# A change to a kernel

A Trainium2 kernel in raw Bass. Each change is traced through the code before it is run; then its result is given, and at the end why.

## The inputs

The reference program's inputs, by name, type and shape:

~~~text
x: float32 [32, 128, 128]
ctx_1024: float32 [32, 128, 128]
L0_attn_ddlerp_w: float32 [128, 128]
L0_attn_mix_r: float32 [128]
L0_attn_mix_k: float32 [128]
L0_attn_mix_v: float32 [128]
L0_attn_mix_g: float32 [128]
L0_attn_mix_w: float32 [128]
L0_attn_r_w: float32 [128, 128]
L0_attn_k_w: float32 [128, 128]
L0_attn_v_w: float32 [128, 128]
L0_attn_g_w: float32 [128, 128]
L0_attn_w_w: float32 [128, 128]
L0_attn_out_w: float32 [128, 128]
L0_attn_gn_weight: float32 [128]
L0_attn_gn_bias: float32 [128]
L0_xattn_wq_w: float32 [128, 1024]
L0_xattn_wq_b: float32 [1024]
L0_xattn_wk_w: float32 [128, 1024]
L0_xattn_wk_b: float32 [1024]
L0_xattn_wv_w: float32 [128, 1024]
L0_xattn_wv_b: float32 [1024]
L0_xattn_mk: float32 [1, 128, 1024]
L0_xattn_mv: float32 [1, 128, 1024]
L0_xattn_wo_w: float32 [1024, 128]
L0_xattn_wo_b: float32 [128]
L0_ffn_router_w: float32 [8, 128]
L0_ffn_w1: float32 [8, 512, 128]
L0_ffn_b1: float32 [8, 512]
L0_ffn_w2: float32 [8, 128, 512]
L0_ffn_b2: float32 [8, 128]
L1_attn_mask: int32 [2, 256]
L1_attn_Wq: float32 [128, 128]
L1_attn_Wk: float32 [128, 128]
L1_attn_Wv: float32 [128, 128]
L1_attn_gq: float32 [8]
L1_attn_bq: float32 [8]
L1_attn_gk: float32 [8]
L1_attn_bk: float32 [8]
L1_attn_Wo: float32 [128, 128]
L1_attn_bo: float32 [128]
L1_xattn_W_proj: float32 [128, 128]
L1_xattn_b_proj: float32 [128]
L1_ffn_weight: float32 [128, 128]
L1_ffn_bias: float32 [128]
L1_ffn_delta_w: float32 [128, 4]
L1_ffn_delta_act: float32 [1]
~~~

## The kernel

This version passes the check below. Parts that the changes do not touch are left out, as marked.

~~~python
from contextlib import ExitStack
import concourse.bass as bass
from concourse import mybir
F32 = mybir.dt.float32
F32R = mybir.dt.float32r
BF16 = mybir.dt.bfloat16
U32 = mybir.dt.uint32
I32 = mybir.dt.int32
ALU = mybir.AluOpType
ACT = mybir.ActivationFunctionType
AX = mybir.AxisListType
D = 128
T = 128
SEQS = 32
GS = 4
GROUPS = SEQS // GS
N = GS * T
H = 16
DH = D // H
# ... lines 20 to 33 left out
def bcast(ap, axis, n):
    shape = list(ap.shape)
    shape.insert(axis, n)
    return ap.unsqueeze(axis).to_broadcast(shape)
CAP = SEQS * T + T
TILES = 2 * SEQS * T // T + E - 1
ROWS = E * CAP + (TILES + 2) * T
ROUNDS = SEQS * T // T
LOADS, STORES = 6, 4
# ... lines 43 to 49 stand in the diff
BLOCKS = [("self", 0), ("self", 1)]
for _g in range(GROUPS - 2):
    BLOCKS += [("local", _g), ("self", _g + 2)]
BLOCKS += [("local", GROUPS - 2), ("local", GROUPS - 1)]
SELF_AT = [8 * BLOCKS.index(("self", _g)) for _g in range(GROUPS)]
LOCAL_AT = [8 * BLOCKS.index(("local", _g)) for _g in range(GROUPS)]
UNITS_H = 8 * len(BLOCKS)
SELF = {"load": -44, **{f"gather{k}": 2 * k - 48 for k in range(2 * GS)},
        "sum0": -40, "sum1": -38, "sum2": -30, "sum3": -29, "stat0": -28, "stat1": -27, "nm": -26, "xn0": -26, "xn1": -26,
        "dxt": -25, "bias": -25, "qk0": -24, "qk1": -23, "qk2": -22, "qk3": -21, "square": -21, "v": -19, "reduce": -20,
        "guess": -18, "inv0": -18, "inv1": -16, "inv2": -15, "kn": -14, "qn": -13,
        "qp": None, "kt0": -13, "qt0": -12, "kt1": -11, "kt2": -7, "qt2": -6, "qt1": -5, "kt3": -2, "qt3": -1}
SELF_BY_SLOT = {
    1: {"load": None, **{f"gather{k}": None for k in range(2 * GS)},
        "sum0": None, "sum1": None, "sum2": None, "sum3": 0, "stat0": 0, "stat1": 0, "nm": 1, "xn0": 1, "xn1": 1,
        "dxt": 2, "bias": 7, "qk0": None, "qk1": None, "qk2": None, "qk3": None, "qp": 2, "square": 2, "v": 3,
# ... lines 66 to 97 left out
def group_at(slot, offset):
    g, r = divmod(slot - offset, SLOTS)
    return g if r == 0 and 0 <= g < GROUPS else None
# ... lines 101 to 132 left out
                order[name, g] = len(order)
    return order
SEMS = (
    "ld_w", "ld_a", "ld_b", "ld_m", "in_ya0", "in_ya1", "in_ya2", "in_ya3",
    "dve", "su_half", "su_set", "su_act", "su_dve", "su_pe",
# ... lines 138 to 144 stand in the diff
    "m_tab", "m_zd", "in_m0", "in_m1", "in_m2", "in_m3", "in_m4", "in_m5",
    "st_m0", "st_m1", "st_m2", "st_m3",
    "m_xt", "m_xc", "m_w", "m_up", "m_ht", "m_dn", "m_y", "m_fr", "m_fr_read",
    "m_pad", "in_g",
    "h7", "h7_read", "in_ctk0", "in_ctk1",
# ... lines 150 to 157 left out
def decoder(nc, d):
    ctx = ExitStack()
    with ctx:
        S = {n: ctx.enter_context(nc.semaphore(n)) for n in SEMS}
        P = ctx.enter_context(nc.psum_tensor("P", [128, 8, 512], F32))
# ... lines 163 to 167 left out
        ident = sb("ident", [128, 128])
# ... lines 169 to 202 left out
        def link(eng, ins):
            dve_steps[0] += 1
            ins.then_inc(S["dve"], 1)
            eng.wait_ge(S["dve"], dve_steps[0])
# ... lines 207 to 211 left out
        def b3(t):
            return t.rearrange("p (b t) -> p b t", b=GS)
        def quantise_parts(eng, dst, src, n, factor, scratch, small):
# ... lines 215 to 219 left out
            def scale():
# ... lines 221 to 259 left out
        def ln_tails(dve, k, seqs, src, dst, rs_sem, rs_count, done):
            dve.wait_ge(S[rs_sem], rs_count)
            for b in seqs:
                nc.vector.tensor_scalar(dst[:, b, :], src[:, b, :], mvs[:, k, b, 0:1], rstd[:, k, b:b + 1],
                                        ALU.subtract, ALU.mult).then_inc(S[done], 1)
# ... lines 265 to 277 left out
        def inv_sqrt_step(dve, v, y, t, done=None):
            link(dve, nc.vector.scalar_tensor_tensor(out=t, in0=y, scalar=-0.5, in1=y,
                                                     op0=ALU.mult, op1=ALU.mult))
            link(dve, nc.vector.tensor_tensor(t, t, v, ALU.mult))
            m = nc.vector.scalar_tensor_tensor(out=y, in0=t, scalar=1.5, in1=y, op0=ALU.add, op1=ALU.mult)
            if done:
                m.then_inc(S[done], 1)
            else:
                link(dve, m)
        def load(eng, loads, sem):
            with nc.allow_non_contiguous_dma(reason="weights, once"):
                for dst, src in loads:
                    eng.dma_start(dst[tuple(slice(None) for _ in dst.shape)], src).then_inc(S[sem], 16)
        kv_qk = ctx.enter_context(nc.sbuf_tensor("kv_qk", [128, E * F], F32, side="right"))
# ... lines 292 to 300 left out
        def gates(dve, g, half_tanh):
# ... lines 302 to 305 left out
            link(dve, nc.vector.tensor_tensor(pos[:, :, :], pos[:, :, :], bcast(slot[:, 0, here], 2, E), ALU.is_equal))
            link(dve, nc.vector.tensor_tensor(gated[:, :, :], gate[:, :, :], pos[:, :, :], ALU.mult))
            link(dve, nc.vector.tensor_reduce(gate_a[:, here], gated[:, :, :], AX.X, ALU.add))
            link(dve, nc.vector.tensor_tensor(gated[:, :, :], gate[:, :, :], gated[:, :, :], ALU.subtract))
            link(dve, nc.vector.tensor_reduce(gate_b[:, here], gated[:, :, :], AX.X, ALU.add))
        def first_phase():
            own = ExitStack()
            def sb1(name, shape, dt=F32):
                return own.enter_context(nc.sbuf_tensor(name, shape, dt))
            tri = sb1("tri", [128, 128], BF16)
            ones = sb1("ones", [128, 128], BF16)
# ... lines 317 to 324 stand in the diff
            bqk = sb1("bqk", [128, 2, 8])
            bqs = sb1("bqs", [128, 8])
            bv = sb1("bv", [128, H * DK])
            mv = sb1("mv", [128, H * DK])
            wo = sb1("wo", [128, 8, 128])
            rw = sb1("rw", [128, E])
            dlt = sb1("dlt", [128, 5])
            pol = sb1("pol", [128, 5])
# ... lines 333 to 335 left out
            V = sb1("V", [128, GS, H * DK])
            KV = kv_qk.rearrange("p (j n) -> p j n", n=N)
            R8 = r8_w1.rearrange("p (j n) -> p j n", n=N)
            pr = sb1("pr", [128, 3, 1024])
            ptS = sb1("ptS", [128, 2, 1024])
            aoT = sb1("aoT", [128, GS, 8, T])
            lerp = mixing[:, 0:3 * N].rearrange("p (k n) -> p k n", n=N)
            th, dif, now_less, r_out, v_out, kk, dec, gs = [mixing[:, k * N:(k + 1) * N] for k in range(3, 11)]
            XS = mixing[:, 11 * N:].rearrange("p (b t) -> p b t", b=GS)
            tT = sb1("tT", [128, N])
            hn = sb1("hn", [128, 4, 64])
            x1 = sb1("x1", [128, GS, 128])
            xb = sb1("xb", [128, 3, GS, 128])
            xn = sb1("xn", [128, GS, 128])
            xTb = sb1("xTb", [128, N])
            ctP = sb1("ctP", [128, 2, N])
            lg = sb1("lg", [128, GS, E])
            lgsum = sb1("lgsum", [128, GS])
# ... lines 354 to 365 stand in the diff
            def filled(name, g):
                return b7[name, g] + 1
            def rows_of(g, b):
                if g == GROUPS - 1:
                    return mixing[:, (8 + b) * 128:(9 + b) * 128]
                return xnC[:, b, :]
            loads_0 = [
# ... lines 373 to 379 stand in the diff
            ]
            loads_b = [
                (wk, d["wk"]), (wq, d["wq"]), (wv, d["wv"]), (bv, bcast(d["bv"], 0, 128)),
                (mkT, d["mkT"].rearrange("(c p) m -> p c m", p=128)),
                (mv, d["mv"]), (wo, d["wo"].rearrange("(c p) n -> p c n", p=128)),
                (mask8, d["mask8"]), (tri8, bcast(d["tri8"], 0, 128)),
# ... lines 386 to 392 left out
            def qk_chunk(s):
                g, k = divmod(s + 8, SLOTS)
                return (g, 2 * (k // 4) + k % 2, k % 4 < 2) if 0 <= g < GROUPS else None
# ... lines 396 to 416 left out
            def sync_program(sp):
# ... lines 418 to 420 left out
                for s in range(FIRST, LAST):
# ... lines 422 to 427 left out
                    if g is not None:
                        sp.wait_ge(S["b7_read"], filled("v", g))
# ... lines 430 to 433 left out
                    if g is not None:
                        sp.wait_ge(S["b7_read"], filled("r", g))
# ... lines 436 to 439 left out
                        if g:
                            sp.wait_ge(S["a_scan"], DH * g - 2)
                        sp.dma_start(KV[:, 0:4, :], repeated("scr_v", 0)).then_inc(S["rep_v0"], 16)
                    g = group_at(s, -33)
                    if g is not None:
                        sp.wait_ge(S["st_r"], 16 * g + 16)
                        if g:
                            sp.wait_ge(S["a_kr"], DH * g - 4)
                        sp.dma_start(R8[:, 0:4, :], repeated("scr_r", 0)).then_inc(S["rep_r0"], 16)
                    g = group_at(s, -30)
                    if g is not None:
                        if g:
                            sp.wait_ge(S["b7"], filled("o", g - 1))
                        sp.dma_start(KV[:, 4:8, :], repeated("scr_v", 4)).then_inc(S["rep_v1"], 16)
# ... lines 454 to 460 stand in the diff
                        if g >= 3:
                            sp.wait_ge(S["st_x"], 16 * (g - 2))
                            sp.wait_ge(S["c_xn"], GS * (g - 2))
                        sp.dma_start(xb[:, g % 3, :, :], d["x"][rows(g)].rearrange("b t c -> t b c"))\
# ... lines 465 to 479 left out
                    if s == UNITS - 40:
                        sp.wait_ge(S["m_pad"], 1)
                        with nc.allow_non_contiguous_dma(reason="weights, once"):
                            for j in range(4):
                                sp.dma_start(gbs[32 * j:32 * j + DH, 0:4],
# ... lines 485 to 491 stand in the diff
                          .then_inc(S["ld_m"], 16)
                        with nc.allow_non_contiguous_dma(reason="weights, once"):
                            for c in range(FC):
                                sp.dma_start(mixing[:, 0:E * D].rearrange("p (e c) -> p e c", c=D)[:, :, c],
# ... lines 496 to 504 left out
                sp.wait_ge(S["st_x"], 16 * GROUPS)
            def pool_program(pool):
                nc.gpsimd.memset(zero[:, :], 0.0)
                nc.gpsimd.memset(gbs[:, :], 0.0).then_inc(S["m_pad"], 1)
                for s in range(FIRST, LAST + 16):
                    for j in range(DH if s > 0 else 0):
                        g = group_at(s, -30 + 2 * j)
                        if g is not None:
                            pool.wait_ge(S["b_nd"], s)
                            pool.wait_ge(S["a_scan"], DH * g + j + 1)
                            pool.wait_ge(S[f"rep_r{j // 4}"], 16 * g + 16)
                            nc.gpsimd.tensor_tensor(KV[:, j, :], KV[:, j, :], R8[:, j, :], ALU.mult).then_inc(S["a_kr"], 1)
                        g = group_at(s, -31 + 2 * j)
                        if g is not None:
                            pool.wait_ge(S["b_nd"], s)
                            pool.wait_ge(S["b7_read"], filled("k", g))
                            pool.wait_ge(S[f"rep_v{j // 4}"], 16 * g + 16)
                            nc.gpsimd.tensor_tensor(KV[:, j, :], KV[:, j, :], kk[:, :], ALU.mult).then_inc(S["a_kv"], 1)
                    g = group_at(s, -41)
                    if g is not None and s > 0:
                        pool.wait_ge(S["a_dif"], 3 * g + 1)
                        pool.wait_ge(S["a_fac"], g + 1)
                        nc.gpsimd.tensor_tensor(dif[:, :], dif[:, :], th[:, :], ALU.mult).then_inc(S["a_dif"], 1)
                        pool.wait_ge(S["a_dif"], 3 * g + 2)
                        nc.gpsimd.tensor_tensor(b3(now_less[:, :]), XS[:, :, 1:T + 1], b3(dif[:, :]), ALU.subtract)\
                          .then_inc(S["a_dif"], 1)
# ... lines 531 to 537 left out
                    if g is not None:
                        pool.wait_ge(S["b_xn"], GS * g + GS)
                        nc.gpsimd.tensor_tensor(xb[:, g % 3, :, :], xb[:, g % 3, :, :], bcast(bias4[:, 0, :], 1, GS),
                                                ALU.add).then_inc(S["a_xb"], 1)
# ... lines 542 to 563 left out
            def tensor_program(pe):
                n_q = n_k = n_v = n_wo = 0
                def bank7_free(name, g):
                    if b7[name, g]:
                        pe.wait_ge(S["b7_read"], b7[name, g])
# ... lines 569 to 571 left out
                def transposed(src):
                    for b in range(GS):
                        m = nc.tensor.transpose(bank7[:, b * T:(b + 1) * T], src[:, b * T:(b + 1) * T], ident[:, :])
                    m.then_inc(S["b7"], 1)
# ... lines 576 to 578 left out
                for s in range(FIRST, LAST):
                    if s == -23:
                        pe.wait_ge(S["su_dve"], 1)
                        nc.tensor.transpose(P[:, 5, 0:128], wfq, ident[:, :]).then_inc(S["su_pe"], 1)
# ... lines 583 to 616 left out
                    g = group_at(s, BANK7["norm"])
                    if g is not None:
                        bank7_free("norm", g)
                        pe.wait_ge(S["a_xn"], GS * g + GS)
                        transposed(flat(xn[:, :, :]))
                    g = group_at(s, BANK7["dd"])
                    if g is not None:
                        bank7_free("dd", g)
                        nc.tensor.matmul(bank7, wA[:, 0, :], XS[:, :, 0:T], start=True, stop=True)\
                          .then_inc(S["b7"], 1)
                    for k, (name, home) in enumerate((("r", 0), ("v", 1), ("k", 2), ("w", 0))):
                        g = group_at(s, BANK7[name])
                        if g is not None:
                            bank7_free(name, g)
                            pe.wait_ge(S["a_lerp"], 5 * g + k + 1)
                            nc.tensor.matmul(bank7, wA[:, 1 + k, :], lerp[:, home, :], start=True, stop=True)\
                              .then_inc(S["b7"], 1)
                    g = group_at(s, BANK7["g"])
# ... lines 635 to 657 stand in the diff
                        m.then_inc(S["b7"], 1)
                    g = group_at(s, BANK7["xt"])
                    if g is not None:
                        bank7_free("xt", g)
                        pe.wait_ge(S["b_xn"], GS * g + GS)
                        transposed(flat(xn[:, :, :]))
                    chain = chain_at(s, "cxt")
                    if chain:
                        c, g, lo, hi = chain
                        bank7_free("cxt", c)
                        pe.wait_ge(S["c_xn"], GS * g + hi)
                        for b in range(lo, hi):
                            m = nc.tensor.transpose(bank7[:, b * T:(b + 1) * T], rows_of(g, b), ident[:, :])
                        m.then_inc(S["b7"], 1)
                    chain = chain_at(s, "lg")
                    if chain:
                        c, g, lo, hi = chain
                        bank7_free("lg", c)
# ... lines 676 to 678 left out
                        m.then_inc(S["b7"], 1)
                    chain = chain_at(s, "cum")
                    if chain:
# ... lines 682 to 692 left out
                        m.then_inc(S["b7"], 1)
                    done = max(0, min(i + 1, UNITS))
                    chunk = qk_chunk(s)
                    if chunk:
# ... lines 697 to 704 left out
                        else:
                            pe.wait_ge(S["b7_read"], filled("xt", g))
# ... lines 707 to 750 left out
            def scalar_program(act):
                act.wait_ge(S["su_half"], 1)
                nc.scalar.activation(rs[:, 0, 0:GS], mhalf[:, :], ACT.Tanh)
                def got(name, g):
                    act.wait_ge(S["b7"], filled(name, g))
                for s in range(FIRST, LAST):
# ... lines 757 to 779 left out
                    if s == -43:
                        act.wait_ge(S["ld_a"], 16 * len(loads_a))
                        nc.scalar.mul(bqs[:, :], bqk[:, 0, :], DK ** -0.5)
                        nc.scalar.activation(pol[:, :], dlt[:, :], ACT.Tanh, scale=4.0).then_inc(S["su_act"], 1)
# ... lines 784 to 798 left out
                    if g is not None:
# ... lines 800 to 802 left out
                        else:
                            act.wait_ge(S["a_dif"], 3 * g)
                        nc.scalar.copy(XS[:, :, 1:T + 1], b3(bank7)).then_inc(S["b7_read"], 1)
                    g = group_at(s, BANK7["dd"])
                    if g is not None:
                        got("dd", g)
                        if g > 1:
                            act.wait_ge(S["a_silu"], g - 1)
                        nc.scalar.activation(th[:, :], bank7, ACT.Tanh).then_inc(S["b7_read"], 1)
                        act.wait_ge(S["b7_read"], filled("dd", g))
                        nc.scalar.activation(th[:, :], th[:, :], ACT.Tanh, scale=0.5).then_inc(S["a_th"], 1)
                    for name, dst, sem, count in (("r", r_out, "st_r", 16), ("v", v_out, "st_v", 16),
                                                  ("k", kk, "a_kv", DH)):
                        g = group_at(s, BANK7[name])
                        if g is not None:
                            got(name, g)
                            if g:
                                act.wait_ge(S[sem], count * g)
                            nc.scalar.copy(dst[:, :], bank7).then_inc(S["b7_read"], 1)
                    g = group_at(s, BANK7["w"])
                    if g is not None:
                        got("w", g)
                        if g:
                            act.wait_ge(S["a_scan"], DH * g)
                        nc.scalar.activation(dec[:, :], bank7, ACT.Tanh, scale=0.5).then_inc(S["b7_read"], 1)
                    g = group_at(s, BANK7["g"])
                    if g is not None:
                        got("g", g)
                        act.wait_ge(S["a_dif"], 3 * g + 5 if g + 1 < GROUPS else 3 * g + 3)
                        if g:
# ... lines 833 to 843 stand in the diff
                        got("cxt", c)
                        nc.scalar.copy(tT[:, lo * T:hi * T], bank7[:, lo * T:hi * T]).then_inc(S["b7_read"], 1)
                    chain = chain_at(s, "tanh")
                    if chain:
                        c, g, lo, hi = chain
# ... lines 849 to 851 left out
                    if chunk:
                        g, c, keys = chunk
                        if keys:
                            act.wait_ge(S["b_kp"], 8 * g + c + 1)
                            nc.scalar.activation(KT[:, c, 0:N], P[:, 3, :], ACT.Identity, bias=bqk[:, 1, c:c + 1])\
                              .then_inc(S["b_k"], 1)
                        else:
                            act.wait_ge(S["b_qp"], 8 * g + c + 1)
                            nc.scalar.activation(QT[:, c, :], P[:, 3, :], ACT.Identity, bias=bqs[:, c:c + 1],
# ... lines 861 to 866 stand in the diff
                w3 = wD[:, 0:256].rearrange("p (g c) -> p g c", c=DH)
                link(dve, nc.vector.tensor_reduce(hm, w3, AX.X, ALU.add))
                link(dve, nc.vector.tensor_scalar(hm, hm, 1.0 / DH, None, ALU.mult))
                link(dve, nc.vector.tensor_tensor(w3, w3, bcast(hm, 2, DH), ALU.subtract))
                link(dve, nc.vector.tensor_scalar(dlt[:, :], pol[:, :], 0.5 * LN2, None, ALU.mult))
# ... lines 872 to 877 left out
                scale, scaled, spacing, rounding = quantise_parts(dve, wfq.unsqueeze(1), wf.unsqueeze(1), 1,
                                                                  sfac[:, 0:4], qs, small)
                scale()
                scaled()
                spacing()
                rounding().then_inc(S["su_dve"], 1)
            def vector_program(dve):
# ... lines 885 to 891 left out
                n3 = [hn[:, k, :].rearrange("p (b g) -> p b g", b=GS) for k in range(3)]
                o4 = on.rearrange("p (b g c) -> p b g c", b=GS, c=DH)
                q4 = sq.rearrange("p (b g c) -> p b g c", b=GS, c=DH)
                def scan(s, late):
                    for j in range(DH):
                        g = group_at(s, -31 + 2 * j)
                        if g is not None and (s > 0 and s % SLOTS in (3, 5)) == late:
                            dve.wait_ge(S["a_kv"], DH * g + j + 1)
                            nc.vector.tensor_tensor_scan(KV[:, j, :], dec[:, :], KV[:, j, :], 0.0, ALU.mult, ALU.add)\
                              .then_inc(S["a_scan"], 1)
                for s in range(FIRST, LAST):
# ... lines 903 to 912 left out
                    if chunk:
# ... lines 914 to 916 left out
                        dve.wait_ge(S["a_xb"], g + 1)
# ... lines 918 to 933 left out
                    if chain:
                        c, g, lo, hi = chain
                        dve.wait_ge(S["b7"], filled("cum", c))
# ... lines 937 to 939 left out
                        nc.vector.tensor_tensor(base[:, :], base[:, :], bank7[:, GS * E:GS * E + E], ALU.add)\
                          .then_inc(S["b7_read"], 1)
                        dve.wait_ge(S["b7_read"], filled("cum", c))
                    scan(s - 1, True)
                    if 0 <= s < UNITS:
# ... lines 945 to 947 left out
                        nc.vector.tensor_reduce(nm[:, s % 3, 0:4].rearrange("p (a h) -> p a h", a=2),
                                                scores(s).rearrange("p a (h k) -> p a h k", k=KEYS),
                                                AX.X, ALU.max, negate=True).then_inc(S["b_max"], 1)
                    g = group_at(s, -53)
                    if g is not None:
                        dve.wait_ge(S["in_x1"], 16 * g + 16)
                        ln_heads(dve, 0, ALL, x1, "a_mv")
                        ln_eps(dve, 0, 0, GS, "a_mv", GS * g + GS, "a_ve")
                    g = group_at(s, -50)
                    if g is not None:
# ... lines 958 to 968 stand in the diff
                    g = group_at(s, -41)
                    if g is not None and s <= 0:
                        dve.wait_ge(S["a_fac"], g + 1)
                        nc.vector.tensor_tensor(dif[:, :], dif[:, :], th[:, :], ALU.mult).then_inc(S["a_dif"], 1)
                        dve.wait_ge(S["a_dif"], 3 * g + 2)
                        nc.vector.tensor_tensor(b3(now_less[:, :]), XS[:, :, 1:T + 1], b3(dif[:, :]), ALU.subtract)\
                          .then_inc(S["a_dif"], 1)
                    for i, (offset, home) in enumerate(((-39, 0), (-38, 1), (-34, 2), (-33, 0), (-32, 1))):
                        g = group_at(s, offset)
                        if g is not None:
                            dve.wait_ge(S["a_dif"], 3 * g + 3)
                            if i < 3 and g:
                                dve.wait_ge(S["b7"], filled("g", g - 1))
                            elif i >= 3:
                                dve.wait_ge(S["b7"], filled("rv"[i - 3], g))
                            nc.vector.scalar_tensor_tensor(out=lerp[:, home, :], in0=dif[:, :], scalar=mix[:, i:i + 1],
                                                           in1=now_less[:, :], op0=ALU.mult, op1=ALU.add)\
                              .then_inc(S["a_lerp"], 1)
# ... lines 987 to 989 left out
                    if g is not None:
                        dve.wait_ge(S["b7_read"], filled("w", g))
                        link(dve, nc.vector.tensor_scalar(dec[:, :], dec[:, :], 0.5 * EXP_MHALF, 0.5 * EXP_MHALF,
                                                          ALU.mult, ALU.add))
                        nc.vector.memset(b3(dec[:, :])[:, :, 0:1], 0.0).then_inc(S["a_dec"], 1)
                        dve.wait_ge(S["a_dec"], g + 1)
# ... lines 996 to 1027 stand in the diff
                        dve.wait_ge(S["in_xb"], 16 * g + 16)
                        dve.wait_ge(S["b7"], filled("out", g))
                        nc.vector.tensor_tensor(home, home, b3(bank7), ALU.add).then_inc(S["b7_read"], 1)
                        dve.wait_ge(S["b7_read"], filled("out", g))
                        ln_heads(dve, 1, ALL, home, "b_mv")
                        ln_eps(dve, 1, 0, GS, "b_mv", GS * g + GS, "b_ve")
                    g = group_at(s, -8)
                    if g is not None:
                        if g + 2 < GROUPS:
                            dve.wait_ge(S["b7"], filled("norm", g + 2))
                        else:
                            dve.wait_ge(S["b7"], filled("xt", g - 1))
# ... lines 1040 to 1049 left out
                    if chain:
# ... lines 1051 to 1054 left out
                        for b in range(lo, hi):
                            nc.vector.tensor_scalar(rows_of(g, b), xb[:, g % 3, b, :], mvs[:, 2, b, 0:1], rstd[:, 2, b:b + 1],
                                                    ALU.subtract, ALU.mult).then_inc(S["c_xn"], 1)
                    chain = chain_at(s, "order")
                    if chain:
                        c, g, lo, hi = chain
                        dve.wait_ge(S["b7_read"], filled("lg", c))
# ... lines 1062 to 1113 left out
                    for j in range(DH):
                        g = group_at(s, -31 + 2 * j)
                        if g is not None and s <= 0:
                            dve.wait_ge(S["b7_read"], filled("k", g))
                            dve.wait_ge(S[f"rep_v{j // 4}"], 16 * g + 16)
                            nc.vector.tensor_tensor(KV[:, j, :], KV[:, j, :], kk[:, :], ALU.mult).then_inc(S["a_kv"], 1)
                    scan(s, False)
                    for j in range(DH):
                        g = group_at(s, -30 + 2 * j)
                        if g is not None and s <= 0:
                            dve.wait_ge(S["a_scan"], DH * g + j + 1)
                            dve.wait_ge(S[f"rep_r{j // 4}"], 16 * g + 16)
                            nc.vector.tensor_tensor(KV[:, j, :], KV[:, j, :], R8[:, j, :], ALU.mult).then_inc(S["a_kr"], 1)
                        if g is not None and j:
                            dve.wait_ge(S["a_kr"], DH * g + j + 1)
                            m = nc.vector.tensor_tensor(KV[:, j, :], KV[:, j - 1, :], KV[:, j, :], ALU.add)
                            if j == DH - 1:
                                m.then_inc(S["a_o"], 1)
# ... lines 1132 to 1134 left out
                    if chain:
                        c, g, lo, hi = chain
                        dve.wait_ge(S["b7"], filled("lg", c))
                        nc.vector.tensor_copy(lg[:, lo:hi, :], bank7[:, lo * E:hi * E].rearrange("p (b e) -> p b e", e=E))\
                          .then_inc(S["b7_read"], 1)
# ... lines 1140 to 1149 left out
        def second_phase(homes):
# ... lines 1151 to 1156 left out
            xt = sb2("xt", [128, LOADS, 128])
# ... lines 1158 to 1179 left out
            def sync_program(sp):
# ... lines 1181 to 1188 left out
                sp.wait_ge(S["c_sc"], 16 * 2 * GS * GROUPS)
# ... lines 1190 to 1249 left out
            def tensor_program(pe):
                def transposed(t):
                    pe.wait_ge(S[f"in_m{t % LOADS}"], 16 * (t // LOADS + 1))
                    if t >= 2:
                        pe.wait_ge(S["m_xc"], t - 1)
                    nc.tensor.transpose(P[:, t % 2, 0:128], xt[:, t % LOADS, :], ident[:, :]).then_inc(S["m_xt"], 1)
# ... lines 1256 to 1295 left out
                nc.tensor.transpose(P[0:3, 7, 0:128], vals[:, :], ident[:, :]).then_inc(S["m_turn"], 1)
# ... lines 1297 to 1314 left out
            def scalar_program(act):
                nc.scalar.activation(rs[:, 0, 0:GS], mhalf[:, :], ACT.Gelu)
                def front(name, b):
# ... lines 1318 to 1328 left out
                    elif name == "kt":
                        act.wait_ge(S["su_g"], 1)
                        m = nc.scalar.activation(kT0[:, :, b * T:(b + 1) * T], by_heads, ACT.Identity, bias=gbs[:, 5:6],
                                                 scale=gbs[:, 2:3])
                    else:
                        m = nc.scalar.activation(qT0[:, :, b * T:(b + 1) * T], by_heads, ACT.Identity, bias=gbs[:, 1:2],
                                                 scale=gbs[:, 0:1])
# ... lines 1336 to 1339 left out
                for t in range(TILES):
# ... lines 1341 to 1343 left out
                    for c in range(FC):
                        m = nc.scalar.activation(hT[:, t % 3, c, :], P[:, 2 + t % 2, c * 128:(c + 1) * 128], ACT.Gelu,
                                                 bias=b1[:, bass.ds(e1 + c, 1)])
# ... lines 1347 to 1360 left out
            def vector_program(dve):
                dve.wait_ge(S["st_x"], 16 * GROUPS)
# ... lines 1363 to 1366 left out
                place, spare, its_round, its_expert, behind, at_row, past = [cand[:, k:k + 1] for k in range(7)]
# ... lines 1368 to 1495 left out
        def third_phase(homes):
# ... lines 1497 to 1499 left out
            qS, kS, vD, xb, ya, yb, xnD, xTd, qkv, qkq, hn = homes
# ... lines 1501 to 1529 left out
            bank7 = P[:, 7, :]
# ... lines 1531 to 1538 left out
            def filled(name, g):
                return h7[name, g] + 1
# ... lines 1541 to 1652 left out
            def tensor_program(pe):
                def bank7_free(name, g):
                    if h7[name, g]:
                        pe.wait_ge(S["h7_read"], h7[name, g])
# ... lines 1657 to 1828 left out
            def scalar_program(act):
                def got(name, g):
                    act.wait_ge(S["h7"], filled(name, g))
# ... lines 1832 to 1836 left out
                def operands(s, middle):
                    for b in range(GS):
                        g = self_at(s, f"kt{b}")
                        if g is not None and ((f"kt{b}", g) in MIDDLE) == middle:
# ... lines 1841 to 1843 left out
                            nc.scalar.activation(kTd[g % 2][:, :, b * T:(b + 1) * T],
                                                 bank7.rearrange("p (a n) -> p a n", a=4), ACT.Identity,
                                                 bias=gbs[:, 5:6], scale=gbs[:, 2:3]).then_inc(S["h7_read"], 1)
                        g = self_at(s, f"qt{b}")
                        if g is not None and ((f"qt{b}", g) in MIDDLE) == middle:
# ... lines 1849 to 1851 left out
                            nc.scalar.activation(qTd[g % 2][:, :, b * T:(b + 1) * T],
                                                 bank7.rearrange("p (a n) -> p a n", a=4), ACT.Identity,
                                                 bias=gbs[:, 1:2], scale=gbs[:, 0:1]).then_inc(S["h7_read"], 1)
                    for b in range(GS):
                        g = local_at(s, f"e{b}")
                        if g is not None and ((f"e{b}", g) in MIDDLE) == middle:
# ... lines 1858 to 1860 left out
                            nc.scalar.activation(qTe[:, :, b * T:(b + 1) * T],
                                                 bank7.rearrange("p (a n) -> p a n", a=4), ACT.Copy,
                                                 scale=gbs[:, 6:7]).then_inc(S["h7_read"], 1)
# ... lines 1864 to 1868 left out
                for s in range(FIRST_H, LAST_H):
# ... lines 1870 to 1878 left out
                    if 0 <= u < UNITS_H:
# ... lines 1880 to 1883 left out
                        dst = qm[:, n % 2, 2 * r:2 * r + 2, :].rearrange("p t q -> p (t q)")
# ... lines 1885 to 1971 left out
            def vector_program(dve):
# ... lines 1973 to 1975 left out
                for s in range(FIRST_H, LAST_H):
# ... lines 1977 to 2005 left out
                    for k, name in ((1, "kn"), (0, "qn")):
                        g = self_at(s, name)
                        if g is not None:
                            dve.wait_ge(S["d_inv"], g + 1)
                            if k:
                                dst = kS[:, :, :, 0:DH]
                                if g >= 2:
                                    dve.wait_ge(S["h7"], filled("kt3", g - 1))
                            else:
                                dst = qS[:, g % 2, :, :, 0:DH]
# ... lines 2016 to 2170 left out
~~~

## The check

Each version is built for the chip and then run in the instruction-level simulator with its race detector on. The run must end, and the outputs must be finite and agree with the reference within bounds. A version can fail by a data race, a semaphore race, a deadlock, NaN or inf, wrong values, a read of memory that it has not written, or a refusal by the build. The simulator fills memory that was never written with NaN and refuses most reads of bytes that still belong to an earlier tile. The race detector takes semaphore waits and drains, with what follows from them, as order. Queue order serves between TensorE's matmuls and transposes, except in the row-tile case below; on another engine it does not order a compute instruction's write after an earlier compute instruction's read, whatever the distance. It also counts as data races, when nothing orders them, two engines on one PSUM bank and 32-partition quadrant, reads included; two matmuls from different row tiles of one tiling mode into one bank and quadrant; and two Pool instructions in which different Q7 cores both read or both write the same 16 partitions, the cores being counted from each operand's start partition. A wait on an engine's compute instruction covers its earlier compute instructions. Most reads of SBUF or PSUM bytes last written under another tensor's name are refused, padding included.

## Change 1, to the kernel above

~~~diff
--- before.py
+++ after.py
@@ -43,7 +43,7 @@
 SLOTS = 16
 UNITS = SLOTS * GROUPS
 LAG_PT, LAG_PV, LAG_OT = 2, 3, 4
-BANK7 = {"norm": -45, "dd": -44, "v": -36, "r": -35, "k": -33, "w": -32, "g": -24, "o": -15, "og": -10, "out": -9,
+BANK7 = {"norm": -45, "dd": -44, "v": -36, "r": -35, "k": -33, "w": -32, "g": -24, "o": -15, "og": -11, "out": -9,
          "xt": -7, "cxt": 26, "lg": 27, "cum": 30}
 FIRST, LAST = -53, UNITS + 25
 HOMES = 6
@@ -138,7 +138,7 @@
     "in_x1", "in_xb", "in_ct0", "in_ct1", "st_r", "st_v", "rep_r0", "rep_r1", "rep_v0", "rep_v1", "st_x",
     "ln_st", "a_mv", "a_ve", "a_rs", "a_xn", "b_mv", "b_ve", "b_rs", "b_xn", "c_mv", "c_ve", "c_rs", "c_xn",
     "b7", "b7_read",
-    "a_th", "a_fac", "a_dif", "a_lerp", "a_dec", "a_kv", "a_scan", "a_kr", "a_o", "a_silu", "a_og", "a_xb",
+    "a_th", "a_fac", "a_dif", "a_lerp", "a_dec", "a_kv", "a_scan", "a_kr", "a_o", "a_on", "a_silu", "a_og", "a_xb",
     "b_qp", "b_kp", "b_vp", "b_q", "b_k", "b_v",
     "b_s", "b_max", "b_exp", "b_ri", "b_nd", "b_na", "b_pt", "b_pts", "b_pv", "b_ot", "b_wo", "b_add",
     "c_thin", "c_th", "c_sel", "c_pos", "c_sc",
@@ -317,8 +317,8 @@
             tri8 = sb1("tri8", [128, E, E])
             wA = sb1("wA", [128, 7, 128])
             mix = sb1("mix", [128, 5])
-            gnw = sb1("gnw", [128, 128])
-            gnb = sb1("gnb", [128, 128])
+            gnT = sb1("gnT", [128, 2])
+            centre = sb1("centre", [128, 128])
             wq = sb1("wq", [128, H * DK])
             wk = sb1("wk", [128, H * DK])
             wv = sb1("wv", [128, H * DK])
@@ -354,12 +354,13 @@
             selb = sb1("selb", [128, GS, E], BF16)
             g_gt = sb1("g_gt", [128, GS, E, E])
             g_eq = sb1("g_eq", [128, GS, E, E])
-            sq, og, on = R8[:, 5, :], R8[:, 6, :], R8[:, 7, :]
+            sq, onT, on = R8[:, 5, :], R8[:, 6, :], R8[:, 7, :]
             spare = pr[:, 0, :]
             maskf = spare[:, 0:256].rearrange("p (m k) -> p m k", m=2)
             wf, wfq = spare[:, 256:384], spare[:, 384:512]
             qs = [spare[:, 512 + 128 * k:640 + 128 * k].unsqueeze(1) for k in range(3)]
             hm = spare[:, 896:928]
+            head_sum = spare[:, 976:992]
             small = [spare[:, 928 + 16 * k:944 + 16 * k] for k in range(3)]
             b7 = uses_of(BANK7, FIRST, LAST)
             bank7 = P[:, 7, :]
@@ -373,7 +374,7 @@
                 (ident, d["ident"]), (wA, d["wA"].rearrange("m c e -> c m e")), (mix, d["mix"].rearrange("m c -> c m")),
             ]
             loads_a = [
-                (gnw, bcast(d["gn"][0], 0, 128)), (gnb, bcast(d["gn"][1], 0, 128)),
+                (gnT, d["gn"].rearrange("m c -> c m")),
                 (wf, d["wf"]), (dlt[:, 0:4], d["delta_w"]), (dlt[:, 4:5], bcast(d["delta_act"], 0, 128)),
                 (bqk, d["bqk"].rearrange("m (c p) -> p m c", p=128)), (maskf, d["masks"].rearrange("m q k -> q m k")),
                 (wD, d["wD"]), (bias4, bcast(d["bias4"], 0, 128)),
@@ -454,7 +455,7 @@
                     g = group_at(s, -25)
                     if g is not None:
                         if g:
-                            sp.wait_ge(S["b7"], filled("og", g - 1))
+                            sp.wait_ge(S["a_og"], g)
                         sp.dma_start(R8[:, 4:8, :], repeated("scr_r", 4)).then_inc(S["rep_r1"], 16)
                     g = group_at(s, -22)
                     if g is not None:
@@ -485,7 +486,7 @@
                                              d["gbqk"][:, j * DH:(j + 1) * DH].rearrange("m r -> r m"))\
                                   .then_inc(S["in_g"], 16)
                     if s == UNITS - 24:
-                        sp.wait_ge(S["b7"], filled("og", GROUPS - 1))
+                        sp.wait_ge(S["a_og"], GROUPS)
                         sp.dma_start(units_of(r8_w1), d["w1T"].rearrange("h (u f) -> h u f", f=128))\
                           .then_inc(S["ld_m"], 16)
                         sp.dma_start(mixing[:, 8 * N:8 * N + E * D], bcast(d["b2"].rearrange("e h -> (e h)"), 0, 128))\
@@ -635,23 +636,26 @@
                     if g is not None:
                         bank7_free("g", g)
                         pe.wait_ge(S["a_lerp"], 5 * g + 5)
-                        for b in range(GS):
-                            m = nc.tensor.matmul(bank7[:, b * T:(b + 1) * T], lerp[:, 1, b * T:(b + 1) * T],
-                                                 wA[:, 5, :], start=True, stop=True)
-                        m.then_inc(S["b7"], 1)
+                        nc.tensor.matmul(bank7, wA[:, 5, :], lerp[:, 1, :], start=True, stop=True).then_inc(S["b7"], 1)
                     g = group_at(s, BANK7["o"])
                     if g is not None:
                         bank7_free("o", g)
                         pe.wait_ge(S["a_o"], g + 1)
-                        transposed(KV[:, 7, :])
+                        if g == 0:
+                            pe.wait_ge(S["su_dve"], 1)
+                        for b in range(GS):
+                            m = nc.tensor.matmul(bank7[:, b * T:(b + 1) * T], KV[:, 7, b * T:(b + 1) * T], centre[:, :],
+                                                 start=True, stop=True)
+                        m.then_inc(S["b7"], 1)
                     g = group_at(s, BANK7["og"])
                     if g is not None:
                         bank7_free("og", g)
+                        pe.wait_ge(S["a_on"], g + 1)
+                        transposed(on)
+                    g = group_at(s, BANK7["out"])
+                    if g is not None:
+                        bank7_free("out", g)
                         pe.wait_ge(S["a_og"], g + 1)
-                        transposed(og)
-                    g = group_at(s, BANK7["out"])
-                    if g is not None:
-                        bank7_free("out", g)
                         for b in range(GS):
                             m = nc.tensor.matmul(bank7[:, b * T:(b + 1) * T], tT[:, b * T:(b + 1) * T],
                                                  wA[:, 6, :], start=True, stop=True)
@@ -833,11 +837,16 @@
                             act.wait_ge(S["a_og"], g)
                         nc.scalar.activation(th[:, :], bank7, ACT.Tanh, scale=0.5)
                         nc.scalar.copy(gs[:, :], bank7).then_inc(S["b7_read"], 1)
-                    for name, dst in (("o", on), ("og", tT[:, :]), ("xt", xTb[:, :])):
+                    for name, dst in (("o", on), ("xt", xTb[:, :])):
                         g = group_at(s, BANK7[name])
                         if g is not None:
                             got(name, g)
                             nc.scalar.copy(dst, bank7).then_inc(S["b7_read"], 1)
+                    g = group_at(s, BANK7["og"])
+                    if g is not None:
+                        got("og", g)
+                        nc.scalar.activation(onT, bank7, ACT.Identity, bias=gnT[:, 1:2], scale=gnT[:, 0:1])\
+                          .then_inc(S["b7_read"], 1)
                     chain = chain_at(s, "cxt")
                     if chain:
                         c, g, lo, hi = chain
@@ -861,6 +870,11 @@
                                                  scale=DK ** -0.5).then_inc(S["b_q"], 1)
             def setup(dve):
                 dve.wait_ge(S["su_act"], 1)
+                by_head = ident[:, :].rearrange("p (h c) -> p h c", c=DH)
+                link(dve, nc.vector.tensor_reduce(head_sum, by_head, AX.X, ALU.add))
+                nc.vector.scalar_tensor_tensor(out=centre[:, :].rearrange("p (h c) -> p h c", c=DH),
+                                               in0=bcast(head_sum, 2, DH), scalar=-1.0 / DH, in1=by_head,
+                                               op0=ALU.mult, op1=ALU.add)
                 nc.vector.tensor_copy(identb[:, :], ident[:, :])
                 nc.vector.tensor_copy(maskb[:, :, :], maskf[:, :, :])
                 nc.vector.tensor_scalar(tri[:, :], maskf[:, 0, :], 0.0, None, ALU.is_lt)
@@ -958,11 +972,13 @@
                         if g >= 3:
                             dve.wait_ge(S["b7"], filled("xt", g - 3))
                         ln_tails(dve, 0, ALL, x1, xn, "a_rs", g + 1, "a_xn")
-                    g = group_at(s, -42)
+                    g = group_at(s, -43)
                     if g is not None:
                         dve.wait_ge(S["b7_read"], filled("norm", g))
                         nc.vector.tensor_tensor(b3(dif[:, :]), XS[:, :, 1:T + 1], XS[:, :, 0:T], ALU.subtract)\
                           .then_inc(S["a_dif"], 1)
+                    g = group_at(s, -42)
+                    if g is not None:
                         dve.wait_ge(S["a_th"], g + 1)
                         nc.vector.tensor_scalar(th[:, :], th[:, :], -0.5, 0.5, ALU.mult, ALU.add)\
                           .then_inc(S["a_fac"], 1)
@@ -996,32 +1012,29 @@
                     g = group_at(s, -22)
                     if g is not None:
                         dve.wait_ge(S["b7_read"], filled("g", g))
-                        link(dve, nc.vector.tensor_scalar(th[:, :], th[:, :], 0.5, 0.5, ALU.mult, ALU.add))
-                        nc.vector.tensor_tensor(gs[:, :], gs[:, :], th[:, :], ALU.mult).then_inc(S["a_silu"], 1)
+                        nc.vector.scalar_tensor_tensor(out=gs[:, :], in0=th[:, :], scalar=1.0, in1=gs[:, :],
+                                                       op0=ALU.add, op1=ALU.mult).then_inc(S["a_silu"], 1)
                     g = group_at(s, -14)
                     if g is not None:
                         dve.wait_ge(S["b7_read"], filled("o", g))
-                        link(dve, nc.vector.tensor_reduce(n3[0], o4, AX.X, ALU.add))
-                        link(dve, nc.vector.tensor_scalar(hn[:, 0, :], hn[:, 0, :], 1.0 / DH, None, ALU.mult))
-                        link(dve, nc.vector.tensor_tensor(o4, o4, bcast(n3[0], 3, DH), ALU.subtract))
                         link(dve, nc.vector.tensor_tensor(q4, o4, o4, ALU.mult))
-                    g = group_at(s, -13)
-                    if g is not None:
                         link(dve, nc.vector.tensor_reduce(n3[1], q4, AX.X, ALU.add))
                         link(dve, nc.vector.tensor_scalar(hn[:, 1, :], hn[:, 1, :], 1.0 / DH, GN_EPS, ALU.mult, ALU.add))
+                    g = group_at(s, -13)
+                    if g is not None:
                         inv_sqrt_guess(dve, hn[:, 1, :], hn[:, 2, :], hn[:, 3, :])
-                        inv_sqrt_step(dve, hn[:, 1, :], hn[:, 2, :], hn[:, 3, :])
-                    g = group_at(s, -12)
-                    if g is not None:
                         for _ in range(2):
                             inv_sqrt_step(dve, hn[:, 1, :], hn[:, 2, :], hn[:, 3, :])
-                        link(dve, nc.vector.tensor_tensor(o4, o4, bcast(n3[2], 3, DH), ALU.mult))
-                    g = group_at(s, -11)
-                    if g is not None:
-                        link(dve, nc.vector.tensor_tensor(b3(on), b3(on), bcast(gnw[:, :], 1, GS), ALU.mult))
-                        link(dve, nc.vector.tensor_tensor(b3(on), b3(on), bcast(gnb[:, :], 1, GS), ALU.add))
+                    g = group_at(s, -12)
+                    if g is not None:
+                        inv_sqrt_step(dve, hn[:, 1, :], hn[:, 2, :], hn[:, 3, :])
+                        nc.vector.tensor_tensor(o4, o4, bcast(n3[2], 3, DH), ALU.mult).then_inc(S["a_on"], 1)
+                    g = group_at(s, -10)
+                    if g is not None:
+                        dve.wait_ge(S["b7_read"], filled("og", g))
                         dve.wait_ge(S["a_silu"], g + 1)
-                        nc.vector.tensor_tensor(og, on, gs[:, :], ALU.mult).then_inc(S["a_og"], 1)
+                        nc.vector.scalar_tensor_tensor(out=tT[:, :], in0=onT, scalar=0.5, in1=gs[:, :],
+                                                       op0=ALU.mult, op1=ALU.mult).then_inc(S["a_og"], 1)
                     g = group_at(s, -9)
                     if g is not None:
                         home = xb[:, g % 3, :, :]
~~~

### Trace

1. Hunks in order.
- `BANK7`: `og` moves from -10 to -11.
- `SEMS`: new `a_on`.
- Tensors: `gnw`, `gnb` [128,128] become `gnT` [128,2] and `centre` [128,128].
- Views: `og` is renamed `onT` (R8[:,6,:]); new `head_sum` = spare[:, 976:992].
- `loads_a`: two broadcast loads become one transposed load.
- sync: two waits on `b7` "og" become waits on `a_og`.
- PE: `g` is one matmul, `o` multiplies by `centre`, `og` transposes `on` after `a_on`, `out` waits on `a_og`.
- ACT: `og` is an Identity with scale and bias into `onT`.
- setup: builds `centre`.
- DVE: `dif` moves to -43; silu and group norm are reshaped; the final product at -10 writes `tT`.

2. Bank 7 slots modulo 16: norm 3, dd 4, v 12, r 13, k 15, w 0, g 8, o 1, out 7, xt 9, cxt 10, lg 11, cum 14. The new `og` is 5, so no regular use shares its slot. The split chains and `uses_of` are left out. The last `og` is at -11+112 = 101, and regular `cxt` of group 4 is at 90, of group 5 at 106, so neither falls between 101 and `out` at 103.

3. Setup operands. `ident` viewed as [128,16,8] reduces to 16 columns, matching 976:992. `small` ends at 928+48 = 976 and `spare` has 1024 columns, so nothing overlaps. The reduction goes through `link`, so its result is waited for before the next op reads it. `centre` is ident minus 1/8 within each head, symmetric. Has `ident` landed? ACT copies norm of group 0 at -45, after `got`, whose PE transposes read `ident`; `su_act` comes later on ACT, at -43, and setup waits for it. The PE's own load wait is on an omitted line, but any such wait reaches DVE this way.

4. `centre` carries no increment. Its reader has `pe.wait_ge(S["su_dve"], 1)` for g == 0, and `rounding().then_inc(S["su_dve"], 1)` is later on DVE; a wait on an engine's compute instruction covers its earlier compute instructions. `head_sum` lies in `pr`, overwritten by later probabilities; those follow DVE's `b_max`, well after setup.

5. `gnT`: `d["gn"]` was indexed as two rows of 128, so "m c -> c m" gives [128,2]. `load` permits non-contiguous access. ACT waits `16 * len(loads_a)` at -43, and `len` follows the list. The `og` read at -11 is later in ACT order. Scale and bias as [128,1] pointers are legal on an ACTIVATE, as the Trainium skill's ScalarE page says. Space falls by 480 bytes.

6. Layout. `g`: lhsT wA[:,5,:] and rhs lerp [c,512] give [e,512], 2 KiB, one bank. `o`: lhsT KV[:,7,block] is [c,t], rhs `centre`, giving [t,c] centred over each head of 8. `on` is thus time-major, `o4` normalises per head, and `transposed(on)` returns channel-major, matching `gs` and the per-channel `gnT`. `out` uses `tT` as lhsT [c,t], which is what it had. The four `o` matmuls with start=True write disjoint columns, each complete in itself, so cleared bits lose no sum.

7. Arithmetic. `gs` becomes (th+1)*x with th = tanh(x/2), twice silu; the final op multiplies by 0.5. The mean is removed on PE, the variance is sum of squares /8 plus GN_EPS, and inverse-root steps remain 2+1 = 3. Values agree.

8. Does removing the silu link leave an unordered access? DVE waits `b7_read` "g", whose increment is on ACT's `gs` copy, after its `th` write. The later read of `gs` waits `a_silu`, g+1. ACT's next `gs` write, at -8, has `act.wait_ge(S["a_og"], g)` with group index one higher, so the read at -10 is finished. For `dd` of group g+2 at slot -12, ACT needs `a_silu` g+1, supplied at -22.

9. `dif` at -43. Group g+1 writes it at -27+16g; group g's fifth lerp read it at -32. The `dec` `link` after "w" waits on a later DVE step, covering that read, and a Pool read is covered by `a_dif` 3g+3. For s <= 0, DVE multiplies `dif` after waiting only `a_fac`; the `th` op carrying `a_fac` follows the `dif` op on DVE, so that wait covers the RAW. For s > 0 Pool waits both. ACT's write of `XS` is at -45 and DVE waits `b7_read` norm, so two slots suffice with no cycle.

10. Group norm on DVE: q4, reduce and tensor_scalar are each linked. `inv_sqrt_guess` is partly unseen, but its call is unchanged. The last step links, then `o4` is scaled in place with `a_on`; PE waits `a_on`, g+1. ACT's next write into `on` waits `b7` "o" of g+1, after PE's `og` transpose, so the WAR is ordered.

11. Can `tT`, now written by DVE and ACT, collide? DVE at -10 waits `b7_read` "og". That ACT read follows `b7` "og", which covers PE's earlier `lg` and `out` matmuls reading `tT`; ACT's own earlier `cxt` copies precede the same increment. In the other direction, ACT's next `cxt` copy follows PE's `cxt`, after `out`, which waited `a_og`. Both directions hold by waits.

12. `onT` in R8[:,6,:]: Pool's `a_kr` reads of rows 4 to 7 are waited for by DVE before `a_o`, then PE `o`, ACT, DVE, `a_on`, PE `og`, ACT, so ACT's write is ordered. The refill at -25 waits `a_og`, g: group g-1's product has read `onT`, and through `b7_read` "og" PE has read `on`; `sq` is earlier DVE work. At s = 104, `a_og` = 8 arrives from DVE slot 102, covering R8.

13. Deadlock: DVE -12 gives `a_on`, PE -11, ACT -11, DVE -10 gives `a_og`, PE -9, DVE -9. For g = 0, a middle g = 3 (slots 36, 37, 37, 38, 39) and g = 7 (100, 101, 101, 102, 103), every step waits on an earlier or the same slot. PE's `og` needs the bank from `dd` of g+2 at -12, which waits only on -22. For g = 6 and 7 that `dd` does not exist, and the earlier use is older still. `a_on` is incremented once per group by DVE alone and waited for by PE alone.

14. No fault stands. The riskiest new access is DVE's write of `tT` at -10, closed by `dve.wait_ge(S["b7_read"], filled("og", g))`. Residual doubt lies in the omitted `uses_of` and chain lines and in the 480-byte shift of later tensors. The forecast is that the version passes.

Verdict before the run: it passes the check (chance of passing: 84 in 100).

### Result

The version passed the check.

## Why change 1 passed

A near version failed with a data race:

~~~text
RaceCondition: Single-core race (core 0)
WRITE(pr) without proper synchronization with prior op READ(pr) which is DVE instruction #56, but this WRITE is only synchronized with DVE instructions through #55.
Prior Instruction I-26844 : DVE TensorScalarPtr wait:S[dve]>=1 out=[dt.float32@centre_set:[[128, 128], [1, 128]]] in=[dt.float32@pr_set+896:[[3072, 128], [1, 16], [0, 8]], -0.125, dt.float32@ident_set:[[128, 128], [1, 128]]] op0=AluOpType.mult reverse0=False op1=AluOpType.add reverse1=False apply_transpose=False is_tensor_scalar_addr=False is_scalar_tensor_tensor=True is_tensor_tensor_scan=False negate_second_output=False 
[cut]
~~~

From that version to this one:

~~~diff
--- before.py
+++ after.py
@@ -361,4 +361,5 @@
             qs = [spare[:, 512 + 128 * k:640 + 128 * k].unsqueeze(1) for k in range(3)]
             hm = spare[:, 896:928]
+            head_sum = spare[:, 976:992]
             small = [spare[:, 928 + 16 * k:944 + 16 * k] for k in range(3)]
             b7 = uses_of(BANK7, FIRST, LAST)
@@ -871,7 +872,7 @@
                 dve.wait_ge(S["su_act"], 1)
                 by_head = ident[:, :].rearrange("p (h c) -> p h c", c=DH)
-                link(dve, nc.vector.tensor_reduce(hm[:, 0:H], by_head, AX.X, ALU.add))
+                link(dve, nc.vector.tensor_reduce(head_sum, by_head, AX.X, ALU.add))
                 nc.vector.scalar_tensor_tensor(out=centre[:, :].rearrange("p (h c) -> p h c", c=DH),
-                                               in0=bcast(hm[:, 0:H], 2, DH), scalar=-1.0 / DH, in1=by_head,
+                                               in0=bcast(head_sum, 2, DH), scalar=-1.0 / DH, in1=by_head,
                                                op0=ALU.mult, op1=ALU.add)
                 nc.vector.tensor_copy(identb[:, :], ident[:, :])
~~~

The easiest place to break was the scratch for the head sums. The `scalar_tensor_tensor` that builds `centre` has no increment, and no printed wait between it and `tensor_reduce(hm, w3, AX.X, ALU.add)` covers its read. The check's rule decides this: on an engine other than TensorE, queue order does not order a compute instruction's write after an earlier compute instruction's read, whatever the distance.

Here `head_sum = spare[:, 976:992]` is its own scratch. `hm` is 896 to 928, the three `small` views end at 928 + 48 = 976, and the `qs` views end at 896. No printed setup write touches those columns again. The next `link` waits for the `hm` reduction and so covers the `scalar_tensor_tensor`.

The near version put the sums in `hm[:, 0:H]`. Its message shows that operation reading `pr_set+896` after `wait:S[dve]>=1`, and a later WRITE(pr) synchronized only through #55, while the read is #56. #55 is likely the linked head-sum reduction. The writer is cut from the message; it is likely the `hm` reduction over `w3`. The passing version differs only in the added view and the two uses of it. Whether a chip would go wrong there is not run.

The trace in hindsight. The forecast was right. Step 3 came nearest: its "976:992" and "928+48 = 976" show the separate scratch. Of the scratch it asked only about overlap and the linked read of the sums; the unlinked read of `head_sum` against a later setup write was never asked about by name, though the separate columns that step found leave no such write.

Step 13 is false in "which waits only on -22". PE's `dd` of g+2 also calls `bank7_free("dd", g)`, whose preceding bank use is norm of g+2 at -45 + 32 = -13. That is still earlier than -12, so no cycle follows.

Step 4's claim about later probabilities in `pr`, and step 2's reliance on `uses_of` and the chains, rest on left-out lines. The pass settles both doubts for the simulator, along with the 480-byte shift.

To carry over. When a change adds an unlinked VectorE read of a scratch view, look for the next write of those columns on the same engine and for a wait between that covers the read. On VectorE, queue order does not order that write after the read for this race detector; separate columns remove the hazard, or a wait orders it.
